# A change to a kernel

A Trainium2 kernel in raw Bass for eight cores. Each change is traced through the code before it is run; then its result is given, and at the end why.

## The inputs

From the reference program:

~~~python
kernel_name = 'mk_prb_d1_jaxref_1024_d50ef4'
~~~

The reference program's inputs, by name, type and shape, before any split over the cores:

~~~text
L0_attn_x: float32 [8, 2048, 1024]
L0_attn_down_w: float32 [1024, 512]
L0_attn_down_b: float32 [512]
L0_attn_up_w: float32 [512, 1024]
L0_attn_up_b: float32 [1024]
L0_attn_norm1_w: float32 [512]
L0_attn_norm2_w: float32 [1024]
L0_attn_qkv1_w: float32 [256, 768]
L0_attn_qkv1_b: float32 [768]
L0_attn_proj1_w: float32 [256, 256]
L0_attn_proj1_b: float32 [256]
L0_attn_rpb1: float32 [19, 8]
L0_attn_qkv2_w: float32 [256, 768]
L0_attn_qkv2_b: float32 [768]
L0_attn_proj2_w: float32 [256, 256]
L0_attn_proj2_b: float32 [256]
L0_attn_rpb2: float32 [39, 8]
L0_attn_ffn_w1: float32 [1024, 2048]
L0_attn_ffn_b1: float32 [2048]
L0_attn_ffn_w2: float32 [2048, 1024]
L0_attn_ffn_b2: float32 [1024]
L0_ffn_rw1: float32 [1024, 1024]
L0_ffn_rb1: float32 [1024]
L0_ffn_rw2: float32 [1024, 8]
L0_ffn_rb2: float32 [8]
L0_ffn_ew1: float32 [8, 1024, 2048]
L0_ffn_eb1: float32 [8, 2048]
L0_ffn_ew2: float32 [8, 2048, 1024]
L0_ffn_eb2: float32 [8, 1024]
~~~

## The kernel

This version passes the check below. Parts that the changes do not touch are left out, as marked.

~~~python
import numpy as np
import ml_dtypes
from contextlib import ExitStack
import concourse.bass as bass
import concourse.mybir as mybir
from concourse.bass_utils import run_bass_kernel_spmd
F32 = mybir.dt.float32
BF16 = mybir.dt.bfloat16
U32 = mybir.dt.uint32
AF = mybir.ActivationFunctionType
ALU = mybir.AluOpType
AX = mybir.AxisListType
BFNP = ml_dtypes.bfloat16
T = 2048
D = 1024
NTC = 16
NNT = 4
QSCALE = 0.17677669529663687
BLK = 256
CAP = [4, 3, 3, 3, 3, 3, 2, 2]
NPOS = 23
ORDER = [0, 1, 2, 6, 7, 3, 4, 5]
SEQ = [ORDER.index(g) for g in range(8)] + [8]
POS = [(g, i) for g in ORDER for i in range(CAP[g])]
START = [POS.index((g, 0)) for g in range(8)]
RING = 27
NONE = 64.0
NCH = 18
NTILE = 36
WINDOW = [10, 20]
SHIFT = [5, 10]
XIW = 2080
NPAD = [2, 12]
def _pack_vec(v, chunks):
    return np.ascontiguousarray(np.asarray(v, np.float32).reshape(chunks, 128).T)
def _bias_tile(rpb, w, G):
    n = G * w
    coords = np.arange(w)
    ridx = coords[:, None] - coords[None, :] + w - 1
    out = np.full((8, n, n), -30000.0, np.float32)
    for g in range(G):
        sl = slice(g * w, (g + 1) * w)
        for h in range(8):
            out[h][sl, sl] = np.asarray(rpb, np.float32)[ridx, h]
    return np.ascontiguousarray(np.concatenate(list(out), axis=1))
def _wrap_mask(w):
    lab = np.arange(w) < w // 2
    am = np.where(lab[:, None] != lab[None, :], -100.0, 0.0).astype(np.float32)
    return np.ascontiguousarray(np.tile(am, (1, 8)))
def _w1_rows(w):
    w = np.asarray(w, np.float32)
    n = w.shape[0]
    return np.ascontiguousarray(
        w.reshape(n, 8, 128, 8, 256).transpose(0, 3, 2, 1, 4)).reshape(n * 1024, 2048)
def _w2_rows(w):
    w = np.asarray(w, np.float32)
    n = w.shape[0]
    return np.ascontiguousarray(
        w.reshape(n, 4, 4, 128, 2, 512).transpose(0, 4, 1, 3, 2, 5)).reshape(n * 1024, 2048)
def _route_consts():
# ... lines 61 to 67 left out
    r[:, 40:88] = np.tile(np.arange(2, 8), 8)
    r[:, 88:136] = np.repeat(e, 6) - NONE
    r[:, 136:168] = np.tile(np.arange(4), 8)
# ... lines 71 to 73 left out
    r[:, 256:288] = np.tile(np.arange(16), 2)
# ... lines 75 to 78 left out
F_PACK = [("rtc", 288), ("dbc", 4), ("n1c", 4), ("n2c", 8), ("ubc", 8), ("qb1", 4), ("qb2", 4),
          ("pb1", 2), ("pb2", 2), ("fb1c", 16), ("rb1c", 8), ("rb2r", 8), ("epsc", 2), ("eb1c", 128)]
F_COL = {}
# ... lines 82 to 85 left out
F_ALL = _n
def build_consts(inp):
    c = {}
    f = {}
    c["cb"] = np.concatenate(
        [np.eye(128), np.ones((128, 128)), np.triu(np.ones((128, 128)), 1),
         np.full((128, 128), 1.0 / 512), np.full((128, 128), 1.0 / 1024),
         np.tile(np.arange(128), (128, 1))], axis=1).astype(BFNP)
# ... lines 94 to 132 left out
BRANCH = {
# ... lines 134 to 138 left out
WSHAPES = {
# ... lines 140 to 146 left out
def build_nc():
    nc = bass.Bass("TRN2", target_bir_lowering=False)
    es = ExitStack()
    xd = nc.dram_tensor("x", [T, D], F32, kind="ExternalInput")
    outd = nc.dram_tensor("out", [T, D], F32, kind="ExternalOutput")
    CN = {}
    for n, (shp, dt) in {**BRANCH, **WSHAPES}.items():
        CN[n] = nc.dram_tensor(n, shp, dt, kind="ExternalInput")
    XR = nc.dram_tensor("XR", [T, D], BF16, kind="Internal")
    YG = nc.dram_tensor("YG", [NPOS * BLK, D], BF16, kind="Internal")
    XND = nc.dram_tensor("XND", [128, 8 * 2048], BF16, kind="Internal")
    SIZE = {F32: 4, BF16: 2, U32: 4}
    top = 229344
    KB = 1024
    def at(name, shape, dt, off):
        nbytes = int(np.prod(shape[1:])) * SIZE[dt]
        assert off % 32 == 0 and off + nbytes <= top, (name, off, nbytes)
        t = nc.alloc_sbuf_tensor_at(name, shape, dt, offset=off)
        return t, off + (nbytes + 31) // 32 * 32
# ... lines 166 to 177 left out
    CF, o = at("CF", [128, F_ALL], F32, o)
    CB, o = at("CB", [128, 768], BF16, o)
    DUM, o = at("DUM", [128, 8], F32, o)
    XI, o = at("XI", [128, 4 * XIW], BF16, o)
# ... lines 182 to 184 left out
    p, _ = ring, None
# ... lines 186 to 188 left out
    RT = {}
# ... lines 190 to 192 left out
    PS, _ = at("PSB", [128, 192], F32, q)
    RT["TMB"], _ = at("r_TMB", [128, 256], F32, q + KB)
    HV, q = at("HV", [128, 32 * 92], BF16, q)
    CPI, _ = at("CPI", [128, 768], BF16, q)
    OHH, q = at("OHH", [128, 32 * 46], BF16, q)
    CMP, q = at("CMP", [128, 1536], BF16, q)
    DPM, _ = at("DPM", [128, 768], BF16, q)
    EBT, _ = at("EBT", [128, 512], F32, q)
# ... lines 201 to 210 left out
    WQ = [None, None]
    WPJ = [None, None]
    CS = {}
# ... lines 214 to 231 left out
    RSTD, _ = at("RSTD", [128, 4 * 512], F32, tmp)
# ... lines 233 to 248 left out
    XNR = [None, None]
    XNR[0], p = at("XNR0", [128, 8 * 512], BF16, p)
    XA = [None, None]
# ... lines 252 to 260 left out
    PF = es.enter_context(nc.psum_tensor("PF", [128, 4096], F32))
    def bank(i):
        return PF[:, 512 * i: 512 * i + 512]
    def bank16(i):
        return bank(i).bitcast(BF16)
# ... lines 266 to 268 left out
    XA3 = [XA[s][:, :].rearrange("p (c x) -> p c x", c=8) for s in range(2)]
    ident, ones, tri = CB[:, 0:128], CB[:, 128:256], CB[:, 256:384]
    mean512, mean1024, count = CB[:, 384:512], CB[:, 512:640], CB[:, 640:768]
    def cs(n, a, b):
        return CF[:, F_COL[n] + a: F_COL[n] + b]
    def cap(n, col, *dims):
        return bass.AP(CF, F_COL[n] + col, [[F_ALL, 128]] + [list(d) for d in dims])
    def sem(name):
        return es.enter_context(nc.semaphore(name))
# ... lines 278 to 297 left out
    low_s, high_s, ix_ps, idx_s, eb1h_s = (sem("low"), sem("high"), sem("ix_ps"), sem("idx"),
                                           sem("eb1h"))
    pick_s, rk_ps, rk_s, rows_s, wix_s, cix_s, eb1p_s = (
        sem("pick"), sem("rk_ps"), sem("rk"), sem("rows"), sem("wix"), sem("cix"), sem("eb1p"))
    dn_ps, xi_s, xs_ps = sem("dn_ps"), sem("xi"), sem("xs_ps")
# ... lines 303 to 314 left out
    TILES = []
# ... lines 316 to 324 left out
    UPC = [0]
    for g in range(NTILE):
        UPC.append(UPC[-1] + 2 * len(TILES[g][4]))
    UPTOT = UPC[NTILE]
    KC = [8 * (c + 1) + 8 * ((c + 1) // 9) for c in range(NCH)]
    def place(g, c):
        return (16 * SEQ[g] + c) % RING
    loads = [0] * RING
    LANDED = {}
# ... lines 334 to 343 left out
    def chunk(g, c):
        return WR[:, 2048 * place(g, c): 2048 * place(g, c) + 2048]
# ... lines 346 to 348 left out
    def _(e):
        def x_in(tc):
            p4 = tc % 4
            if tc >= 4:
                e.wait_ge(xnt_s, tc - 3)
            e.dma_start(XST[:, 1024 * p4: 1024 * p4 + 1024],
                        xd.ap()[128 * tc: 128 * tc + 128, :]).then_inc(d_x[p4], 16)
        def row_out(tc):
            e.wait_ge(xnt_s, tc + 1)
            e.dma_start(XR.ap()[128 * tc: 128 * tc + 128, :],
                        XNT[:, 1024 * tc: 1024 * tc + 1024]).then_inc(d_xr, 16)
        x_in(0)
        e.dma_start(CB[:, :], CN["cb"].ap()).then_inc(d_cb, 16)
        x_in(1)
        e.dma_start(CF[:, :], CN["cf"].ap()).then_inc(d_cf, 16)
# ... lines 364 to 373 left out
        def block_out(p):
            for t in range(2):
                e.wait_ge(y_s, 4 * p + 3 + t)
                e.dma_start(YG.ap()[BLK * p + 128 * t: BLK * p + 128 * t + 128, :],
                            YS[:, 1024 * t: 1024 * t + 1024]).then_inc(d_ys[t], 16)
        def xn_in(nt):
            e.dma_start(XNR3[nt % 2][:, :, :],
                        XND.ap().rearrange("p (c x) -> p c x", c=8)[
                            :, :, 512 * nt: 512 * nt + 512]).then_inc(d_xnr[nt % 2], 16)
        for p in range(NPOS):
            if p == NCH + 2:
                e.wait_ge(up_in, UPTOT)
                e.wait_ge(d_xn, 16)
                xn_in(0)
            elif p == NPOS - 2:
                e.wait_ge(tp_ps, 2 * NPOS)
                xn_in(1)
            block_out(p)
        e.wait_ge(l2_ps, 8 * NPOS)
        for tc in range(3):
            e.dma_start(XT[:, 1024 * tc: 1024 * tc + 1024],
                        xd.ap()[128 * tc: 128 * tc + 128, :]).then_inc(d_xt[tc], 16)
        for tc in range(NTC):
            b = tc % 3
            if tc in (2, 6):
                e.wait_ge(xa2_s, 8 * (tc // 4 + 1))
                xn_in(tc // 4 + 2)
            e.wait_ge(o_s, 2 * tc + 2)
            e.dma_start(outd.ap()[128 * tc: 128 * tc + 128, :],
                        XT[:, 1024 * b: 1024 * b + 1024]).then_inc(d_out[b], 16)
            if tc + 3 < NTC:
                e.wait_ge(d_out[b], 16 * (tc // 3 + 1))
                e.dma_start(XT[:, 1024 * b: 1024 * b + 1024],
                            xd.ap()[128 * (tc + 3): 128 * (tc + 3) + 128, :]).then_inc(d_xt[b], 16)
        for b in range(3):
            e.wait_ge(d_out[b], 16 * len(range(b, NTC, 3)))
    @block.gpsimd
    def _(e):
        def load(dst, src, k, s):
            e.dma_start(dst[:, :].rearrange("p (k m) -> p k m", k=k),
                        CN[src].ap().rearrange("(k p) m -> p k m", p=128)).then_inc(s, 16)
        last_row, last_token, last_weight = (e.to_reg(NPOS * BLK - 1), e.to_reg(T - 1),
                                             e.to_reg(8191))
        e.wait_ge(d_x[1], 16)
        for j in range(4):
            e.dma_start(WR1[:, :].rearrange("p (k m) -> p k m", k=8)[:, :, 256 * j: 256 * j + 256],
                        CN["r1w"].ap().rearrange("(k p) m -> p k m", p=128)[
                            :, :, 256 * j: 256 * j + 256]).then_inc(d_r1[j], 16)
        load(WR2, "r2w", 8, d_r2)
        e.wait_ge(xnt_s, 12)
        load(WDOWN, "dw", 8, d_down)
        load(WQ[0], "q1w", 2, d_q[0])
        load(WQ[1], "q2w", 2, d_q[1])
        load(WPJ[0], "p1w", 2, d_p[0])
        load(WPJ[1], "p2w", 2, d_p[1])
        e.dma_start(B2R[:, :], CN["b2r"].ap()).then_inc(d_b2, 16)
        def fetch(s):
            g, c = (ORDER + [8])[s // 16], s % 16
            src = ("e1w" if c < 8 else "e2w") if g < 8 else ("f1w" if c < 8 else "f2w")
            if g < 8:
                e.indirect_dma_start(
                    chunk(g, c), None, CN[src].ap(),
                    bass.IndirectOffsetOnAxis(ap=WIX[:, 8 * g + c % 8: 8 * g + c % 8 + 1], axis=0),
                    bounds_check=last_weight, oob_is_err=False).then_inc(d_ring[s % RING], 16)
            else:
                e.dma_start(chunk(g, c),
                            CN[src].ap()[128 * (c % 8): 128 * (c % 8) + 128, :]).then_inc(
                                d_ring[s % RING], 16)
        def refetch(p, c):
            g, i = POS[p]
            j = 8 * (4 * g + i) + c % 8
            e.indirect_dma_start(
                chunk(g, c), None, CN["e1w" if c < 8 else "e2w"].ap(),
                bass.IndirectOffsetOnAxis(ap=CIX[:, j: j + 1], axis=0),
                bounds_check=last_weight, oob_is_err=False).then_inc(d_ring[place(g, c)], 16)
        def released(p, c):
            g, i = POS[p]
            if i < CAP[g] - 1:
                refetch(p + 1, c)
            elif c < 5 and 16 * SEQ[g] + c + RING < 144:
                fetch(16 * SEQ[g] + c + RING)
            if c >= 5 and i == (1 if SEQ[g] == 7 else 0):
                if p == 0 and c == 11:
                    e.wait_ge(eb1p_s, 1)
                fetch(16 * SEQ[g] - 16 + c + RING)
        def block_in(p, t):
            if t == 0 and p >= 2:
                e.wait_ge(tp_ps, 2 * p - 2)
            at_ = 2048 * (p % 2) + 1024 * t
            e.indirect_dma_start(
                XBT[:, at_: at_ + 1024], None, XR.ap(),
                bass.IndirectOffsetOnAxis(ap=IDX[:, 2 * p + t: 2 * p + t + 1], axis=0),
                bounds_check=last_token, oob_is_err=False).then_inc(d_xb[p % 2], 16)
        e.wait_ge(wix_s, 1)
        for s in range(8):
            fetch(s)
        e.wait_ge(d_xr, 16 * NTC)
        e.wait_ge(dn_ps, 16)
        e.wait_ge(d_xn, 16)
        e.wait_ge(idx_s, 1)
        block_in(0, 0)
        block_in(0, 1)
        for s in range(8, 16):
            fetch(s)
        block_in(1, 0)
        block_in(1, 1)
        e.wait_ge(xs_ps, 4)
        block_in(2, 0)
        block_in(2, 1)
        e.wait_ge(cix_s, 1)
        for p in range(NPOS):
            if p == NCH + 2:
                e.wait_ge(up_in, UPTOT)
                load(WUP, "uw", 4, d_up)
            for c in range(14, 16):
                if p:
                    e.wait_ge(l1_ps, 16 * p + 2 * (c - 14) + 2)
                    released(p - 1, c)
            for c in range(6):
                e.wait_ge(l1_ps, 16 * p + 2 * c + 6)
                released(p, c)
            for c in range(6, 14):
                e.wait_ge(l2_ps, 8 * p + c - 5)
                released(p, c)
                if p + 3 < NPOS and c in (8, 10):
                    block_in(p + 3, c // 2 - 4)
        for t in range(2):
            e.wait_ge(d_ys[t], 16 * NPOS)
        for tc in range(NTC):
            if tc >= 2:
                e.wait_ge(yx_s, 2 * tc - 2)
            for j in range(2):
                s = 2 * (tc % 2) + j
                e.indirect_dma_start(
                    YB[:, 1024 * s: 1024 * s + 1024], None, YG.ap(),
                    bass.IndirectOffsetOnAxis(ap=ROWS[:, 16 * j + tc: 16 * j + tc + 1], axis=0),
                    bounds_check=last_row, oob_is_err=False).then_inc(d_yb[tc % 2], 16)
    @block.tensor
    def _(e):
        def turn(tc):
            e.wait_ge(xnt_s, tc + 1)
            if tc >= 2:
                e.wait_ge(xn_s, tc - 1)
            for fc in range(8):
                i = e.transpose(bank16(6 + tc % 2)[:, 128 * fc: 128 * fc + 128],
                                XNT[:, 1024 * tc + 128 * fc: 1024 * tc + 128 * fc + 128], ident)
            i.then_inc(xt_ps, 1)
        def route1(nt):
            e.wait_ge(xn_s, 4 * nt + 4)
            for m in range(8):
                n = 8 * nt + m
                if n < 8 and n % 2 == 0:
                    e.wait_ge(d_r1[m // 2], 16)
                if n >= 2:
                    e.wait_ge(g1_s, n - 1)
                for k in range(8):
                    i = e.matmul(bank(n % 2), WR1[:, 1024 * k + 128 * m: 1024 * k + 128 * m + 128],
                                 XN3[:, k, 512 * nt: 512 * nt + 512], start=(k == 0), stop=(k == 7))
                i.then_inc(r_ps, 1)
        def route2(nt):
            e.wait_ge(g1_s, 8 * nt + 8)
            for tc in range(4 * nt, 4 * nt + 4):
                for k in range(8):
                    i = e.matmul(bank(2)[:, 8 * tc: 8 * tc + 8],
                                 G1[:, 2048 * k + 128 * tc: 2048 * k + 128 * tc + 128],
                                 WR2[:, 8 * k: 8 * k + 8], start=(k == 0), stop=(k == 7))
                i.then_inc(lg_ps, 1)
        def down(nt):
            for m in range(4):
                n = 4 * nt + m
                if n >= 2:
                    e.wait_ge(xi_s, n - 1)
                else:
                    e.wait_ge(g1_s, 32)
                for k in range(8):
                    i = e.matmul(bank(n % 2), WDOWN[:, 512 * k + 128 * m: 512 * k + 128 * m + 128],
                                 XN3[:, k, 512 * nt: 512 * nt + 512], start=(k == 0), stop=(k == 7))
                i.then_inc(dn_ps, 1)
        def ranks():
            e.wait_ge(pick_s, 1)
            e.matmul(bank(3)[:, 0:128], tri, AB[:, 64:192], start=True, stop=False)
            e.matmul(bank(3)[:, 0:128], ones, PB1[:, 56:184], start=False, stop=True)
            e.matmul(bank(3)[:, 128:136], ones, PB1[:, 184:192],
                     start=True, stop=True).then_inc(rk_ps, 1)
        def mean_squares(nt):
            if nt >= 2:
                e.wait_ge(rstd_s, nt - 1)
            e.wait_ge(xi_s, 4 * nt + 4)
            for c in range(4):
                i = e.matmul(bank(4 + nt % 2), mean512,
                             SQ[:, 2048 * (nt % 2) + 512 * c: 2048 * (nt % 2) + 512 * c + 512],
                             start=(c == 0), stop=(c == 3))
            i.then_inc(xs_ps, 1)
        def places_t():
            for n in range(32):
                e.wait_ge(low_s, n + 1)
                if n % 16 == 0:
                    e.wait_ge(high_s, 2 * (n // 16) + 2)
                i = e.matmul(bank(2)[:, 0:92], OHLO[:, 128 * n: 128 * n + 128],
                             HV[:, 92 * n: 92 * n + 92], start=(n == 0), stop=(n == 31))
            i.then_inc(ix_ps, 1)
        def gates_t():
            e.wait_ge(wtb_s, 1)
            e.wait_ge(rstd_s, 4)
            e.wait_ge(xb_s, 4)
            for tc in range(NTC):
                i = e.transpose(bank16(5 + tc // 8)[0:8, 128 * (tc % 8): 128 * (tc % 8) + 128],
                                WTB[:, 8 * tc: 8 * tc + 8], ident)
            i.then_inc(wt_ps, 1)
        def query(c):
            br, _, _, col, _ = TILES[2 * c]
            w = 120 + TILES[2 * c + 1][2]
            if c >= 2:
                e.wait_ge(avs_s, 2 * c - 2)
            for b in range(2):
                for k in range(2):
                    i = e.matmul(bank(7)[:, 240 * b: 240 * b + w],
                                 WQ[br][:, 768 * k + 128 * b: 768 * k + 128 * b + 128],
                                 XI3[:, 2 * br + k, col: col + w], start=(k == 0), stop=(k == 1))
            i.then_inc(q_ps, 1)
        def key(c):
            br, _, _, col, _ = TILES[2 * c]
            w = 120 + TILES[2 * c + 1][2]
            e.wait_ge(q_s, 2 * c + 2)
            for b in range(2):
                for k in range(2):
                    i = e.matmul(bank(7)[:, 240 * b: 240 * b + w],
                                 WQ[br][:, 768 * k + 256 + 128 * b: 768 * k + 384 + 128 * b],
                                 XI3[:, 2 * br + k, col: col + w], start=(k == 0), stop=(k == 1))
            i.then_inc(k_ps, 1)
        def value(c):
            e.wait_ge(k_s, KC[c])
            for u in range(2):
                br, _, n, col, _ = TILES[2 * c + u]
                for k in range(2):
                    i = e.matmul(bank(7)[0:n, 256 * u: 256 * u + 256],
                                 XI3[:, 2 * br + k, col: col + n],
                                 WQ[br][:, 768 * k + 512: 768 * k + 768],
                                 start=(k == 0), stop=(k == 1))
            i.then_inc(v_ps, 1)
        def scores(g):
            n, u = TILES[g][2], g % 2
            e.wait_ge(k_s, KC[g // 2])
            if g:
                e.wait_ge(scd, g)
            else:
                e.wait_ge(wfm_s, 3)
            for b in range(2):
                keys = KBD[:, 480 * (2 * b + u): 480 * (2 * b + u) + 480].rearrange(
                    "p (a x) -> p a x", a=4)[:, :, 0:n]
                i = e.matmul(bank(4 + b)[0:n, 0: 4 * n],
                             Q[:, 240 * b + 120 * u: 240 * b + 120 * u + n], keys,
                             start=True, stop=True)
            i.then_inc(sc_ps, 1)
        def probs_t(g):
            n, u = TILES[g][2], g % 2
            e.wait_ge(en_s, g + 1)
            if g:
                e.wait_ge(pts_s, g)
            for j in range(8):
                i = e.transpose(bank16(6)[0:n, 128 * j: 128 * j + n],
                                E[0:n, 960 * u + n * j: 960 * u + n * j + n], ident[0:n, 0:n])
            i.then_inc(pt_ps, 1)
        def values(g):
            n, u = TILES[g][2], g % 2
            c = g // 2
            e.wait_ge(pts_s, g + 1)
            if u:
                e.wait_ge(avs_s, g)
            else:
                e.wait_ge(v_s, 2 * min(c + 2, NCH))
                if c:
                    e.wait_ge(up_in, UPC[2 * c])
            for j in range(8):
                a, b = j % 4, j // 4
                i = e.matmul(bank(7)[32 * a: 32 * a + 32, 128 * b: 128 * b + n],
                             V[0:n, 512 * (c % 2) + 256 * u + 32 * j: 512 * (c % 2) + 256 * u + 32 * j + 32],
                             PTS[0:n, 960 * u + n * j: 960 * u + n * j + n],
                             start=True, stop=True, tile_position=(0, 32 * a))
            i.then_inc(av_ps, 1)
        def project(g):
            br, _, n, _, _ = TILES[g]
            u, c = g % 2, g // 2
            e.wait_ge(avs_s, 2 * c + 2)
            if u:
                e.wait_ge(up_in, UPC[g])
            elif c + 2 < NCH:
                e.wait_ge(v_s, 2 * (c + 3))
            for mc in range(2):
                for kc in range(2):
                    i = e.matmul(bank(7)[:, 128 * mc: 128 * mc + n],
                                 WPJ[br][:, 256 * kc + 128 * mc: 256 * kc + 128 * mc + 128],
                                 AVS[:, 240 * u + n * kc: 240 * u + n * kc + n],
                                 start=(kc == 0), stop=(kc == 1))
            i.then_inc(pj_ps, 1)
        def turn_block(p, b):
            if b == 0:
                e.wait_ge(d_xb[p % 2], 32 * (p // 2 + 1))
            if 2 * p + b:
                e.wait_ge(xb_s, 2 * p + b)
            for c in range(4):
                for t in range(2):
                    i = e.transpose(
                        bank16(6)[:, 256 * c + 128 * t: 256 * c + 128 * t + 128],
                        XBT[:, 2048 * (p % 2) + 1024 * t + 512 * b + 128 * c:
                            2048 * (p % 2) + 1024 * t + 512 * b + 128 * c + 128],
                        ident)
            i.then_inc(tp_ps, 1)
        def layer1(p, m):
            g, _ = POS[p]
            n = 16 * p + m
            if m == 0:
                e.wait_ge(xb_s, 2 * p + 2)
            if m % 2 == 0:
                e.wait_ge(d_ring[place(g, m // 2)], 16 * LANDED[p, m // 2])
            if n >= 2:
                e.wait_ge(ehs_s, n - 1)
            for k in range(8):
                i = e.matmul(bank(m % 2)[:, 0:256],
                             chunk(g, m // 2)[:, 256 * k + 128 * (m % 2): 256 * k + 128 * (m % 2) + 128],
                             XBF[:, 2048 * (p % 2) + 256 * k: 2048 * (p % 2) + 256 * k + 256],
                             start=(k == 0), stop=(k == 7))
            i.then_inc(l1_ps, 1)
        def layer2(p, q):
            g, _ = POS[p]
            h, t = q // 4, q // 2 % 2
            n = 4 * p + 2 * h + t
            if q < 2:
                e.wait_ge(ehs_s, 16 * p + 8 * q + 8)
            if q % 2 == 0 and n >= 2:
                e.wait_ge(y_s, n - 1)
            for k in range(8 * (q % 2), 8 * (q % 2) + 8):
                c = 8 + 4 * h + k // 4
                if t == 0 and k % 4 == 0:
                    e.wait_ge(d_ring[place(g, c)], 16 * LANDED[p, c])
                i = e.matmul(bank(2 + t), EHS[:, 256 * k + 128 * t: 256 * k + 128 * t + 128],
                             chunk(g, c)[:, 512 * (k % 4): 512 * (k % 4) + 512],
                             start=(k == 0), stop=(k == 15))
            i.then_inc(l2_ps, 1)
        def up(nt, m):
            n = 8 * nt + m
            if n:
                e.wait_ge(xa_s, n)
            if nt and m == 0:
                e.wait_ge(rst2_s, nt)
            for k in range(4):
                i = e.matmul(bank(7), WUP[:, 1024 * k + 128 * m: 1024 * k + 128 * m + 128],
                             XI3[:, k, 512 * nt: 512 * nt + 512], start=(k == 0), stop=(k == 3))
            i.then_inc(up_ps, 1)
        def stats(nt):
            e.wait_ge(xa_s, 8 * nt + 8)
            e.wait_ge(sq2_s, 8 * nt + 8)
            for c in range(8):
                i = e.matmul(bank(7), mean1024, H[:, 512 * c: 512 * c + 512],
                             start=(c == 0), stop=(c == 7))
            i.then_inc(st_ps, 1)
        def ffn1(nt, m):
            n = 16 * nt + m
            if m == 0:
                e.wait_ge(h_s, 8 * nt + 8)
            if nt == 0 and m % 2 == 0:
                e.wait_ge(d_ring[place(8, m // 2)], 16 * LANDED[NPOS, m // 2])
            if n >= 2:
                e.wait_ge(mid_s, n - 1)
            else:
                e.wait_ge(ehs_s, 16 * NPOS)
            for k in range(8):
                i = e.matmul(bank(m % 2),
                             chunk(8, m // 2)[:, 256 * k + 128 * (m % 2): 256 * k + 128 * (m % 2) + 128],
                             H[:, 512 * k: 512 * k + 512], start=(k == 0), stop=(k == 7))
            i.then_inc(f1_ps, 1)
        def ffn2(nt, tcl):
            tc = 4 * nt + tcl
            e.wait_ge(mid_s, 16 * nt + 16)
            for h in range(2):
                b = 2 + 2 * (tc % 2) + h
                if tc >= 2:
                    e.wait_ge(o_s, 2 * (tc - 2) + h + 1)
                elif tc == 0:
                    e.wait_ge(y_s, 4 * NPOS)
                for k in range(16):
                    c = 8 + 4 * h + k // 4
                    if tc == 0 and k % 4 == 0:
                        e.wait_ge(d_ring[place(8, c)], 16 * LANDED[NPOS, c])
                    e.matmul(bank(b), MID[:, 512 * k + 128 * tcl: 512 * k + 128 * tcl + 128],
                             chunk(8, c)[:, 512 * (k % 4): 512 * (k % 4) + 512],
                             start=(k == 0), stop=False)
                e.matmul(bank(b), WFM[0:9, 128 * tc: 128 * tc + 128],
                         B2R[0:9, 512 * h: 512 * h + 512], start=False, stop=False)
                e.wait_ge(xa2_s, 8 * nt + 8)
                for c in range(4):
                    i = e.matmul(bank(b)[:, 128 * c: 128 * c + 128],
                                 XA3[nt % 2][:, 4 * h + c, 128 * tcl: 128 * tcl + 128], ident,
                                 start=False, stop=(c == 3))
                i.then_inc(f2_ps, 1)
        e.wait_ge(d_cb, 16)
        for nt in range(NNT):
            for tc in range(4 * nt, 4 * nt + 4):
                turn(tc)
            route1(nt)
            if nt == 1:
                e.wait_ge(d_r2, 16)
            if nt:
                route2(nt - 1)
        route2(3)
        e.wait_ge(d_down, 16)
        down(0)
        ranks()
        down(1)
        mean_squares(0)
        down(2)
        mean_squares(1)
        down(3)
        mean_squares(2)
        mean_squares(3)
        places_t()
        turn_block(0, 0)
        turn_block(0, 1)
        for p in range(NPOS):
            c = p - 1
            for m in range(16):
                layer1(p, m)
                if m == 1 and 0 <= c < NCH:
                    scores(2 * c)
                if m == 3 and 1 <= c <= NCH:
                    probs_t(2 * c - 2)
                if m == 5 and 0 <= c < NCH:
                    scores(2 * c + 1)
                if m == 7 and 1 <= c <= NCH:
                    values(2 * c - 2)
                if m == 8 and 1 <= c <= NCH:
                    probs_t(2 * c - 1)
                if m == 11 and 1 <= c <= NCH:
                    values(2 * c - 1)
                if m == 12 and p + 1 < NPOS:
                    if 1 <= c <= NCH:
                        e.wait_ge(pts_s, 2 * c)
                    turn_block(p + 1, 0)
                if m == 15 and p + 1 < NPOS:
                    turn_block(p + 1, 1)
                if p == NCH + 3 and m % 2:
                    if m == 1:
                        e.wait_ge(d_up, 16)
                        e.wait_ge(up_in, UPTOT)
                    up(0, m // 2)
                if p == NCH + 4 and m == 3:
                    stats(0)
            if p == 0:
                e.wait_ge(xin_s, 16)
                e.wait_ge(pad_s, 1)
                e.wait_ge(d_q[0], 16)
                e.wait_ge(d_q[1], 16)
                e.wait_ge(d_p[0], 16)
                e.wait_ge(d_p[1], 16)
            for q in range(8):
                layer2(p, q)
                if q == 0 and c + 1 < NCH:
                    query(c + 1)
                if q == 1 and c + 1 < NCH:
                    key(c + 1)
                if q == 3 and c + 1 < NCH:
                    value(c + 1)
                if q == 4 and 1 <= c <= NCH:
                    project(2 * c - 2)
                if q == 6 and 1 <= c <= NCH:
                    project(2 * c - 1)
            if p == 0:
                gates_t()
        e.wait_ge(d_b2, 16)
        e.wait_ge(wfm_s, 3)
        for nt in range(NNT):
            for m in range(16):
                ffn1(nt, m)
                if m % 2 and nt < 3:
                    up(nt + 1, m // 2)
            ffn2(nt, 0)
            if nt < 3:
                stats(nt + 1)
            ffn2(nt, 1)
            ffn2(nt, 2)
            ffn2(nt, 3)
    @block.vector
    def _(e):
        chain = [0]
        def link(i):
            i.then_inc(v_chain, 1)
            chain[0] += 1
        def then(i):
            link(i)
            e.wait_ge(v_chain, chain[0])
        def moments(tc):
            p4 = tc % 4
            xs, mv = XST[:, 1024 * p4: 1024 * p4 + 1024], MV4[:, 16 * p4: 16 * p4 + 16]
            e.wait_ge(d_x[p4], 16 * (tc // 4 + 1))
            e.bn_stats(mv[:, 0:6], xs[:, 0:512])
            then(e.bn_stats(mv[:, 6:12], xs[:, 512:1024]))
            e.bn_aggr(mv[:, 12:14], mv[:, 0:12]).then_inc(var_s, 1)
        def normalise(tc):
            p4 = tc % 4
            xs, mv = XST[:, 1024 * p4: 1024 * p4 + 1024], MV4[:, 16 * p4: 16 * p4 + 16]
            e.tensor_scalar(XNT[:, 1024 * tc: 1024 * tc + 1024], xs, mv[:, 12:13], mv[:, 15:16],
                            ALU.subtract, ALU.mult).then_inc(xnt_s, 1)
        for nt in range(NNT):
            for tc in range(4 * nt, 4 * nt + 4):
                moments(tc)
            e.wait_ge(var_s, 4 * nt + 4)
            e.wait_ge(lrs_s, nt + 1)
            for tc in range(4 * nt, 4 * nt + 4):
                normalise(tc)
        e.memset(DUM[:, :], 0.0)
        e.memset(WFM[:, :], 1.0).then_inc(wfm_s, 1)
        e.memset(KBD[:, :], 0.0).then_inc(kbd_s, 1)
        def v(name, *dims, at=0):
            return bass.AP(RT[name], at, [[RT[name].shape[1], 128]] + [list(d) for d in dims])
        def rc(col, *dims):
            return cap("rtc", col, *dims)
        def te(name, at=0):
            return v(name, [8, 16], [1, 8], at=at)
        def per_t(name):
            return v(name, [1, 16], [0, 8])
        def low(*ns):
            for n in ns:
                e.tensor_scalar(OHLO[:, 128 * n: 128 * n + 128], count, v("LOF", [1, 32])[:, n: n + 1],
                                None, ALU.is_equal).then_inc(low_s, 1)
        def then_low(i, *ns):
            link(i)
            low(*ns)
            e.wait_ge(v_chain, chain[0])
        e.wait_ge(d_cf, 16)
        e.wait_ge(d_cb, 16)
        e.memset(AB[:, 0:64], 0.0)
        e.memset(PB1[:, 0:64], 0.0)
        e.wait_ge(d_xr, 16 * NTC)
        e.memset(PS[:, 0:64], 0.0)
        e.wait_ge(lg_ps, NTC)
        lt = bass.AP(LTM, 0, [[128, 128], [8, 16], [1, 8]])
        e.tensor_tensor(lt, bank(2)[:, 0:128].rearrange("p (t j) -> p t j", t=16),
                        cap("rb2r", 0, [0, 16], [1, 8]), ALU.add).then_inc(ltm_s, 1)
        e.wait_ge(ltm_s, 1)
        then(e.reduce_max(v("M1", [1, 16]), lt, axis=AX.X))
        then(e.tensor_tensor(te("EQ"), lt, per_t("M1"), ALU.is_ge))
        then(e.tensor_tensor(te("RV"), te("EQ"), rc(0, [0, 16], [1, 8]), ALU.mult))
        then(e.reduce_max(v("R1", [1, 16]), te("RV"), axis=AX.X))
        then(e.tensor_tensor(te("OHB"), te("RV"), per_t("R1"), ALU.is_equal))
        then(e.scalar_tensor_tensor(te("L2"), te("OHB"), -1e30, lt, ALU.mult, ALU.add))
        then(e.reduce_max(v("M2", [1, 16]), te("L2"), axis=AX.X))
        then(e.tensor_tensor(te("EQ"), te("L2"), per_t("M2"), ALU.is_ge))
        then(e.tensor_tensor(te("RV"), te("EQ"), rc(0, [0, 16], [1, 8]), ALU.mult))
        then(e.reduce_max(v("R2", [1, 16]), te("RV"), axis=AX.X))
        then(e.tensor_tensor(te("OHB", 128), te("RV"), per_t("R2"), ALU.is_equal))
        then(e.tensor_tensor(AB[:, 64:192], v("OHB", [1, 128]), v("OHB", [1, 128], at=128), ALU.add))
        then(e.tensor_tensor(PB1[:, 64:192], AB[:, 64:192], AB[:, 56:184], ALU.add))
        then(e.tensor_tensor(PS[:, 64:192], PB1[:, 64:192], PB1[:, 48:176], ALU.add))
        then(e.tensor_tensor(PB1[:, 64:192], PS[:, 64:192], PS[:, 32:160], ALU.add))
        then(e.tensor_tensor(PS[:, 64:192], PB1[:, 64:192], PB1[:, 0:128], ALU.add))
        e.tensor_copy(PB1[:, 64:192], PS[:, 64:192]).then_inc(pick_s, 1)
        e.tensor_tensor(v("DIF", [1, 16]), v("M2", [1, 16]), v("M1", [1, 16]),
                        ALU.subtract).then_inc(gate_in, 1)
        e.wait_ge(rk_ps, 1)
        e.tensor_copy(v("RK", [1, 136]), bank(3)[:, 0:136]).then_inc(rk_s, 1)
        e.wait_ge(rk_s, 1)
        def p88(name, a, b):
            return v(name, [a, 8], [b, 8])
        cnt = bass.AP(RT["RK"], 128, [[136, 128], [1, 8], [0, 8]])
        rk = bass.AP(RT["RK"], 0, [[136, 128], [8, 16], [1, 8]])
        rk2 = bass.AP(RT["RK"], 0, [[136, 128], [0, 2], [1, 128]])
        rk6 = bass.AP(RT["RK"], 0, [[136, 128], [1, 128], [0, 6]])
        both = ([128, 2], [1, 128])
        per_c = ([8, 32], [1, 8])
        e.tensor_tensor(v("TMB", *both), v("OHB", *both), rk2, ALU.mult)
        then(e.tensor_tensor(p88("T64", 8, 1), cnt, rc(24, [0, 8], [1, 8]), ALU.is_gt))
        e.reduce_sum(v("RC", [1, 32]), v("TMB", *per_c), axis=AX.X)
        then(e.reduce_sum(v("NB", [1, 8]), p88("T64", 8, 1), axis=AX.X))
        e.tensor_copy(RCU[:, :], v("RC", [1, 32]))
        then(e.scalar_tensor_tensor(v("KEY", [1, 8]), v("NB", [1, 8]), 8.0, rc(8, [1, 8]),
                                    ALU.mult, ALU.add))
        e.tensor_scalar(RCU[:, :], RCU[:, :], 127, None, ALU.bitwise_and)
        then(e.tensor_tensor(p88("T64", 8, 1), p88("KEY", 0, 1), p88("KEY", 1, 0), ALU.is_gt))
        e.tensor_copy(v("LOF", [1, 32]), RCU[:, :])
        then(e.reduce_sum(v("G", [1, 8]), p88("T64", 8, 1), axis=AX.X))
        e.tensor_scalar(v("LO1", [1, 32]), v("LOF", [1, 32]), 1.0 / 128, None, ALU.mult)
        then(e.tensor_tensor(p88("OHG", 8, 1), p88("G", 0, 1), rc(16, [1, 8], [0, 8]), ALU.is_equal))
        e.tensor_tensor(p88("T64", 8, 1), p88("OHG", 8, 1), rc(16, [0, 8], [1, 8]), ALU.mult)
        e.tensor_tensor(p88("T64B", 8, 1), p88("OHG", 8, 1), rc(208, [1, 8], [0, 8]), ALU.mult)
        then(e.tensor_tensor(p88("T64C", 8, 1), p88("OHG", 8, 1), rc(200, [1, 8], [0, 8]), ALU.mult))
        then(e.reduce_sum(v("EXG", [1, 8]), p88("T64", 8, 1), axis=AX.X))
        e.scalar_tensor_tensor(bass.AP(WIX, 0, [[64, 128], [8, 8], [1, 8]]),
                               v("EXG", [1, 8], [0, 8]), 1024.0, rc(32, [0, 8], [1, 8]),
                               ALU.mult, ALU.add).then_inc(wix_s, 1)
        e.reduce_sum(v("ST", [1, 8]), p88("T64B", 1, 8), axis=AX.X)
        then(e.reduce_sum(v("CP", [1, 8]), p88("T64C", 1, 8), axis=AX.X))
        b48 = ([6, 8], [1, 6])
        e8 = ([1, 8], [0, 6])
        g4 = ([4, 8], [1, 4])
        per_g = ([1, 8], [0, 4])
        e.tensor_tensor(v("OV", *b48), rc(40, *b48), v("CP", *e8), ALU.is_ge)
        e.tensor_tensor(v("NOV", *b48), rc(40, *b48), v("NB", *e8), ALU.is_lt)
        then_low(e.tensor_tensor(v("HM", [1, 8]), v("NB", [1, 8]), v("CP", [1, 8]), ALU.min))
        e.tensor_tensor(v("OV", [1, 48]), v("OV", [1, 48]), v("NOV", [1, 48]), ALU.mult)
        then_low(e.tensor_scalar(v("HM", [1, 8]), v("HM", [1, 8]), 1.0, None, ALU.max))
        e.tensor_tensor_scan(v("OVS", [1, 48]), v("OV", [1, 48]), v("OV", [1, 48]), 0.0,
                             ALU.add, ALU.max)
        then_low(e.tensor_tensor(p88("T64B", 8, 1), p88("OHG", 8, 1), p88("HM", 0, 1), ALU.mult))
        e.scalar_tensor_tensor(v("OVX", [1, 48]), v("OVS", [1, 48]), 9.0, v("OV", [1, 48]),
                               ALU.add, ALU.mult)
        then_low(e.reduce_sum(v("HG", [1, 8]), p88("T64B", 8, 1), axis=AX.X))
        e.tensor_scalar(v("OVX", [1, 48]), v("OVX", [1, 48]), -9.0, None, ALU.add)
        then_low(e.tensor_tensor(v("FR", *g4), rc(136, *g4), v("HG", *per_g), ALU.is_ge))
        then_low(e.tensor_tensor(v("FR", [1, 32]), v("FR", [1, 32]), rc(168, [1, 32]), ALU.mult), 0, 1)
        then_low(e.tensor_tensor_scan(v("FRS", [1, 32]), v("FR", [1, 32]), v("FR", [1, 32]), 0.0,
                                      ALU.add, ALU.max), 2, 3)
        then_low(e.scalar_tensor_tensor(v("FRK", [1, 32]), v("FRS", [1, 32]), 5.0, v("FR", [1, 32]),
                                        ALU.add, ALU.mult), 4, 5)
        then_low(e.tensor_scalar(v("FRK", [1, 32]), v("FRK", [1, 32]), -5.0, None, ALU.add), 6, 7)
        cmp3 = bass.AP(CMP, 0, [[1536, 128], [32, 48], [1, 32]])
        cmq3 = bass.AP(CMQ, 0, [[1536, 128], [32, 48], [1, 32]])
        then_low(e.tensor_tensor(cmp3, v("OVX", [1, 48], [0, 32]), v("FRK", [0, 48], [1, 32]),
# ... lines 991 to 1018 left out
        for j in range(2):
            oh = bass.AP(OHH, 736 * j, [[1472, 128], [46, 16], [1, 46]])
            cnt46 = bass.AP(CB, 640, [[768, 128], [0, 16], [1, 46]])
            then(e.tensor_tensor(oh, v("HIF", [1, 16], [0, 46], at=16 * j), cnt46, ALU.is_equal))
            e.tensor_tensor(bass.AP(HV, 1472 * j, [[2944, 128], [92, 16], [1, 46]]), oh,
# ... lines 1024 to 1065 left out
        def norm1(nt):
            r = RSTD[:, 512 * nt: 512 * nt + 512]
            e.wait_ge(rstd_s, nt + 1)
            for c in range(4):
                xi = XI3[:, c, 512 * nt: 512 * nt + 512]
                e.scalar_tensor_tensor(xi, r, cs("n1c", c, c + 1), xi, ALU.mult,
                                       ALU.mult).then_inc(xin_s, 1)
        def padding():
            e.wait_ge(xin_s, 16)
            for c in range(4):
                w, np_ = WINDOW[c // 2], NPAD[c // 2]
                e.memset(XI3[:, c, 2048: 2048 + np_], 0.0)
                i = e.tensor_copy(XI3[:, c, 2048 + np_: 2048 + np_ + w // 2], XI3[:, c, 0: w // 2])
            i.then_inc(pad_s, 1)
        def gates():
            e.wait_ge(gate_e, 1)
            then(e.tensor_scalar(v("DIF", [1, 16]), v("EX", [1, 16]), 1.0, None, ALU.add))
            then(e.reciprocal(W1[:, :], v("DIF", [1, 16])))
            then(e.tensor_tensor(W2[:, :], W1[:, :], v("EX", [1, 16]), ALU.mult))
            w1 = bass.AP(W1, 0, [[16, 128], [1, 16], [0, 8]])
            w2 = bass.AP(W2, 0, [[16, 128], [1, 16], [0, 8]])
            e.tensor_tensor(te("TMP"), te("OHB"), w1, ALU.mult)
            then(e.tensor_tensor(te("EQ"), te("OHB", 128), w2, ALU.mult))
            e.tensor_tensor(WTB[:, :], v("TMP", [1, 128]), v("EQ", [1, 128]),
                            ALU.add).then_inc(wtb_s, 1)
        def value_s(c):
            e.wait_ge(v_ps, c + 1)
            for u in range(2):
                br, _, n, _, _ = TILES[2 * c + u]
                at_ = 512 * (c % 2) + 256 * u
                e.tensor_tensor(V[0:n, at_: at_ + 256], bank(7)[0:n, 256 * u: 256 * u + 256],
                                CS[f"vb{br + 1}"][0:n, :], ALU.add).then_inc(v_s, 1)
# ... lines 1098 to 1111 left out
        def shift(g):
            n, u = TILES[g][2], g % 2
            zv = Z[0:n, 960 * u: 960 * u + 8 * n].rearrange("p (j x) -> p j x", j=8)
            e.wait_ge(scd, g + 1)
            then(e.reduce_max(NEG[0:n, 8 * u: 8 * u + 8], zv, axis=AX.X, negate=True))
            e.tensor_tensor(zv, zv, bass.AP(NEG, 8 * u, [[16, n], [1, 8], [0, n]]),
                            ALU.add).then_inc(z_s, 1)
        def norm(g):
            n, u = TILES[g][2], g % 2
            ev = E[0:n, 960 * u: 960 * u + 8 * n].rearrange("p (j x) -> p j x", j=8)
            e.wait_ge(e_s, g + 1)
            then(e.reduce_sum(SUM[0:n, 8 * u: 8 * u + 8], ev, axis=AX.X))
            then(e.reciprocal(RCP[0:n, 8 * u: 8 * u + 8], SUM[0:n, 8 * u: 8 * u + 8]))
            e.tensor_tensor(ev, ev, bass.AP(RCP, 8 * u, [[16, n], [1, 8], [0, n]]),
                            ALU.mult).then_inc(en_s, 1)
        def probs_s(g):
            n, u = TILES[g][2], g % 2
            e.wait_ge(pt_ps, g + 1)
            if g >= 2:
                e.wait_ge(av_ps, g - 1)
            e.tensor_copy(PTS[0:n, 960 * u: 960 * u + 8 * n].rearrange("p (j x) -> p j x", j=8),
                          bank16(6)[0:n, :].rearrange("p (j x) -> p j x", j=8)[:, :, 0:n]).then_inc(
                              pts_s, 1)
        def heads(g):
            n, u = TILES[g][2], g % 2
            e.wait_ge(av_ps, g + 1)
            if g >= 2:
                e.wait_ge(pj_ps, g - 1)
            e.tensor_copy(AVS[:, 240 * u: 240 * u + 2 * n].rearrange("p (b x) -> p b x", b=2),
                          bank(7)[:, 0:256].rearrange("p (b x) -> p b x", b=2)[:, :, 0:n]).then_inc(
                              avs_s, 1)
        def block_f(p, b):
            e.wait_ge(tp_ps, 2 * p + b + 1)
            e.tensor_copy(XBF[:, 2048 * (p % 2) + 1024 * b: 2048 * (p % 2) + 1024 * b + 1024],
                          bank16(6)).then_inc(xb_s, 1)
        def block_y(p, h, t):
            e.wait_ge(l2_ps, 8 * p + 4 * h + 2 * t + 2)
            if h == 0 and p:
                e.wait_ge(d_ys[t], 16 * p)
            e.tensor_copy(YS[:, 1024 * t + 512 * h: 1024 * t + 512 * h + 512],
                          bank(2 + t)).then_inc(y_s, 1)
        def xa(nt, m):
            if m == 0:
                e.wait_ge(d_xnr[nt % 2], 16 * (nt // 2 + 1))
                if nt >= 2:
                    e.wait_ge(f2_ps, 8 * (nt - 1))
            e.wait_ge(up_ps, 8 * nt + m + 1)
            e.scalar_tensor_tensor(XA3[nt % 2][:, m, :], bank(7), cs("ubc", m, m + 1),
                                   XNR3[nt % 2][:, m, :], ALU.add, ALU.add).then_inc(xa_s, 1)
        def squares2(nt):
            e.wait_ge(xa_s, 8 * nt + 8)
            if nt:
                e.wait_ge(f1_ps, 16 * nt)
            for c in range(8):
                x = XA3[nt % 2][:, c, :]
                e.tensor_tensor(H[:, 512 * c: 512 * c + 512], x, x, ALU.mult).then_inc(sq2_s, 1)
        def norm2(nt):
            e.wait_ge(rst2_s, nt + 1)
            for c in range(8):
                e.scalar_tensor_tensor(H[:, 512 * c: 512 * c + 512], RST2[:, :],
                                       cs("n2c", c, c + 1), XA3[nt % 2][:, c, :], ALU.mult,
                                       ALU.mult).then_inc(h_s, 1)
            e.wait_ge(h_s, 8 * nt + 8)
            for c in range(8):
                x = XA3[nt % 2][:, c, :]
                e.tensor_tensor(x, x, XNR3[nt % 2][:, c, :], ALU.add).then_inc(xa2_s, 1)
# ... lines 1178 to 1258 left out
        def then(i):
            i.then_inc(a_chain, 1)
            chain[0] += 1
            e.wait_ge(a_chain, chain[0])
        def deviations(nt):
            def col(j):
                return bass.AP(MV4, j, [[64, 128], [16, 4]])
            e.wait_ge(var_s, 4 * nt + 4)
            then(e.activation(col(14), col(13), AF.Ln, bias=cs("epsc", 0, 1)))
            e.activation(col(15), col(14), AF.Exp, scale=-0.5).then_inc(lrs_s, 1)
        def turned(tc):
            e.wait_ge(xt_ps, tc + 1)
            e.copy(XN3[:, :, 128 * tc: 128 * tc + 128],
                   bank16(6 + tc % 2).rearrange("p (c x) -> p c x", c=8)).then_inc(xn_s, 1)
        def hidden(nt, m):
            n = 8 * nt + m
            e.wait_ge(r_ps, n + 1)
            e.activation(G1[:, 2048 * m + 512 * nt: 2048 * m + 512 * nt + 512], bank(n % 2),
                         AF.Silu, bias=cs("rb1c", m, m + 1)).then_inc(g1_s, 1)
# ... lines 1278 to 1305 left out
        def query_s(c):
            br = TILES[2 * c][0]
            w = 120 + TILES[2 * c + 1][2]
            e.wait_ge(q_ps, c + 1)
            for b in range(2):
                e.activation(Q[:, 240 * b: 240 * b + w], bank(7)[:, 240 * b: 240 * b + w],
                             AF.Identity, bias=QBS[:, 2 * br + b: 2 * br + b + 1],
                             scale=QSCALE).then_inc(q_s, 1)
# ... lines 1314 to 1330 left out
        def expo(g):
            n, u = TILES[g][2], g % 2
            e.wait_ge(z_s, g + 1)
            if g >= 2:
                e.wait_ge(pt_ps, g - 1)
            e.activation(E[0:n, 960 * u: 960 * u + 8 * n], Z[0:n, 960 * u: 960 * u + 8 * n],
                         AF.Exp).then_inc(e_s, 1)
        def projected(g):
            br, _, n, _, pieces = TILES[g]
            e.wait_ge(pj_ps, g + 1)
            for mc in range(2):
                for lo, wdt, tok in pieces:
                    e.activation(XI3[:, 2 * br + mc, tok: tok + wdt],
                                 bank(7)[:, 128 * mc + lo: 128 * mc + lo + wdt], AF.Identity,
                                 bias=cs(f"pb{br + 1}", mc, mc + 1)).then_inc(up_in, 1)
        def silu(p, m):
            g, i = POS[p]
            col = 16 * (4 * g + i) + m
            e.wait_ge(l1_ps, 16 * p + m + 1)
            if m == 0 and p:
                e.wait_ge(l2_ps, 8 * p)
            e.activation(EHS[:, 256 * m: 256 * m + 256], bank(m % 2)[:, 0:256], AF.Silu,
                         bias=EB1P[:, col: col + 1]).then_inc(ehs_s, 1)
        def gelu(nt, m):
            e.wait_ge(f1_ps, 16 * nt + m + 1)
            if m == 0:
                e.wait_ge(f2_ps, 8 * nt) if nt else e.wait_ge(l2_ps, 8 * NPOS)
            e.activation(MID[:, 512 * m: 512 * m + 512], bank(m % 2), AF.Gelu,
                         bias=cs("fb1c", m, m + 1)).then_inc(mid_s, 1)
        def deviations2(nt):
            e.wait_ge(st_ps, nt + 1)
            if nt:
                e.wait_ge(h_s, 8 * nt)
            then(e.activation(RST2[:, :], bank(7), AF.Ln, bias=cs("epsc", 1, 2)))
            e.activation(RST2[:, :], RST2[:, :], AF.Exp, scale=-0.5).then_inc(rst2_s, 1)
# ... lines 1366 to 1403 left out
_NC_CACHE = None
def kernel(**inp):
# ... lines 1406 to 1408 left out
    if _NC_CACHE is None:
        _NC_CACHE = build_nc()
# ... lines 1411 to 1419 left out
~~~

## The check

Each version is built for the chip and then run in the instruction-level simulator with its race detector on. The run must end, and the outputs must be finite and agree with the reference within bounds. A version can fail by a data race, a semaphore race, a deadlock, NaN or inf, wrong values, a read of memory that it has not written, or a refusal by the build. The simulator fills memory that was never written with NaN and refuses most reads of bytes that still belong to an earlier tile.

## Change 1, to the kernel above

~~~diff
--- before.py
+++ after.py
@@ -572,6 +572,9 @@
                 i = e.matmul(bank(2)[:, 0:92], OHLO[:, 128 * n: 128 * n + 128],
                              HV[:, 92 * n: 92 * n + 92], start=(n == 0), stop=(n == 31))
             i.then_inc(ix_ps, 1)
+        def keep_going(n):
+            for _ in range(n):
+                e.matmul(bank(3)[:, 0:384], ident, CB[:, 0:384], start=True, stop=True)
         def gates_t():
             e.wait_ge(wtb_s, 1)
             e.wait_ge(rstd_s, 4)
@@ -786,7 +789,9 @@
         down(3)
         mean_squares(2)
         mean_squares(3)
+        keep_going(20)
         places_t()
+        keep_going(40)
         turn_block(0, 0)
         turn_block(0, 1)
         for p in range(NPOS):
~~~

### Trace

1. Inventory of the diff.
   - Hunk 1 defines `keep_going(n)`: n matmuls with `ident` stationary and `CB[:, 0:384]` moving, into `bank(3)[:, 0:384]`, with no wait and no increment.
   - Hunk 2 issues 20 of them between `mean_squares(3)` and `places_t()`, and 40 more between `places_t()` and `turn_block(0, 0)`.

2. Operand legality. `bank(3)` is `PF[:, 1536:2048]` in F32, so 384 columns are 1536 bytes inside one 2 KiB bank. `ident` is 128x128 BF16 and `CB[:, 0:384]` is BF16 of 128 partitions. CB is 768 columns wide, loaded by the sync queue, and `e.wait_ge(d_cb, 16)` opens the tensor program. Both inputs are therefore written before the read. Each matmul has start and stop set, so it overwrites finite 0/1 data.

3. Printed users of bank 3. `ranks()` writes `bank(3)[:, 0:128]` and `[:, 128:136]`, the last with `.then_inc(rk_ps, 1)`. The vector program does `e.wait_ge(rk_ps, 1)` and `e.tensor_copy(v("RK", [1, 136]), bank(3)[:, 0:136]).then_inc(rk_s, 1)`. `layer2` later writes `bank(2 + t)`, which is bank 3 for t=1, and `ffn2` uses it at the end.

4. Does anything place the first 20 matmuls after the vector read of columns 0:136? PE waits after `ranks()` are: `down(1)` `xi_s` 3 to 6; `mean_squares(0)` `xi_s` 4; `down(2)` `xi_s` 7 to 10; `mean_squares(1)` `xi_s` 8; `down(3)` `xi_s` 11 to 14; `mean_squares(2)` `rstd_s` 1 and `xi_s` 12; `mean_squares(3)` `rstd_s` 2 and `xi_s` 16. None is `rk_s`, and none is `low_s`.

5. Could `xi_s` carry the order indirectly? `down(0)` with n=2 waits `xi_s >= 1`, and n=3 waits `xi_s >= 2`, both before `ranks()` is issued. The vector queue blocks at `rk_ps >= 1` before its unprinted part, and its printed stretch from the logits to that wait increments no `xi_s`. Had the vector engine supplied those first counts after that point, the kernel would already be stuck. GpSimd cannot read PSUM and its printed program has no such increment. The early `xi_s` counts thus come from the scalar engine, whose evacuation lines are left out, as is its main sequence. No printed line makes that engine wait on `rk_s`; its gate input `gate_in` is incremented before the `rk_ps` wait.

6. What did the old code rely on? After `mean_squares(3)` came `places_t()`, whose n=0 trip waits `low_s >= 1`. Every `low_s` increment sits in `low(...)`, called after `e.wait_ge(rk_s, 1)` on the vector queue. That is the line which put all later bank 3 writes after the RK copy. The first `keep_going(20)` stands ahead of it, so that edge does not cover it.

7. Concrete schedule. PE finishes `ranks()`, then runs 12 `down` groups of 8 matmuls, all gated by scalar evacuations. The vector engine normally wakes and copies long before that ends, so RK probably has correct values in the simulated timing. A data race, though, is about ordering: the copy has no semaphore edge to the write at `bank(3)[:, 0:384]`. The Trainium skill's PSUM page treats TensorE and VectorE on one bank and quadrant as needing a semaphore, and elapsed time supplies none.

8. The second batch of 40. It follows all of `places_t()`, with waits `low_s` up to 32, all after `rk_s`. The RK read is ordered before it. The next printed bank 3 writer, `layer2(0, 2)`, is on the same PE queue, whose matmuls complete in program order per the TensorE page; its k=0 has `start`, so junk is overwritten. `places_t` results in bank 2 are untouched.

9. Semaphores and progress. No count changes, so `ix_ps`, `tp_ps` and `xb_s` targets hold; no cycle is added.

10. Weighing. The first batch writes bank 3 without any printed edge from the vector engine's RK copy, and the first visible closing edge, `low_s`, comes afterwards. An unprinted scalar wait on later vector work before the sixteenth `xi_s` or the second `rstd_s` could close it, which leaves real doubt. The forecast is a data race on bank 3, met ahead of any wrong value.

Verdict before the run: it fails with a data race (chance of passing: 29 in 100).

### Result

The version failed with a data race.

~~~text
PsumBankConflict: PSUM bank conflict (core 0): PE WRITE(PF) and the earlier DVE READ(PF) both use PSUM bank 3, partitions 0-31, and nothing orders them: the earlier instruction is DVE instruction #90 and engine PE is only synchronized with DVE instructions through #89.
Prior Instruction I-11041 : DVE TensorCopy out=[dt.float32@r_RK_123_set:[[136, 128], [1, 136]]] in=[dt.float32@PF_set+1536:[[4096, 128], [1, 136]]]  update:S[rk]++1
Current Instruction I-2060 :  PE Matmult out=[dt.float32@PF_set+1536:[[4096, 128], [1, 384]]] in=[dt.bfloat16@CB_55_set:[[768, 128], [1, 384]], dt.bfloat16@CB_55_set:[[768, 128], [1, 128]]] start_tensor_calc=True stop_tensor_calc=True tile_size=(128, 128) tile_position=(0, 0) 
~~~

## Trying a fix

Steps 4 to 7 already found this fault. `Current Instruction I-2060` is a matmul of `keep_going(20)` writing `bank(3)[:, 0:384]`; `Prior Instruction I-11041`, DVE #90, is the RK copy of `bank(3)[:, 0:136]`. PE is ordered only through #89. Waiting on that copy's own `rk_s` before the batch supplies the edge.

~~~diff
--- before.py
+++ after.py
@@ -790,4 +790,5 @@
         mean_squares(2)
         mean_squares(3)
+        e.wait_ge(rk_s, 1)
         keep_going(20)
         places_t()
~~~

The copy itself increments `rk_s`, so the wait orders all 60 added writes after DVE #90. `ranks()` is issued earlier and its `rk_ps` lets the copy run, so no cycle arises and no count changes. Both batches stay. Later printed bank 3 writers sit on the same queue and start afresh. The remaining risk is a reader of bank 3 in the left-out lines, which looks small. Chance of passing: 93 in 100.

The patched version passed the check.

The pass confirms that waiting on the copy's own count closes the conflict, and the check found no second fault behind it; the patched version was not run on a chip. The patch cures the fault with a real edge and keeps all 60 matmuls. It gives up only a possible overlap: the first 20 can no longer start before the RK copy is done. The second batch needed no mending, since `places_t()` and its `low_s` waits precede it.

## Why change 1 failed

The rule, from the Trainium skill's PSUM page, is that TensorE and VectorE accesses to one bank and quadrant need a semaphore between them. Before the change, `layer2` was the next printed writer of the bank, and the `low_s` waits in `places_t()` protected it. On a chip an actual overlap raises `PSUM_COLLISION` and can corrupt the read, and an early overwrite without overlap would spoil the ranks.

The trace in hindsight. The forecast was right. Steps 4 and 6 decided it, and they hold: no wait before the first batch covers the copy, and `low_s` comes after it.

Step 5 rested on left-out scalar lines; the message's bound settles the doubt of step 10, since no hidden edge covers the copy. Step 7's "probably has correct values" is a timing guess. The message does call the vector read the earlier of the two, but no values of RK are shown. Step 8's clearance of the 40 later matmuls agrees with the patched version, which keeps them and passed.

To carry over. When matmuls are inserted into a PSUM bank, find the last read or write by each other engine in the same bank and quadrants and check that a wait covering its completion precedes the insertion, rather than standing in the routine that follows it.
